# A change to a kernel

A Trainium2 kernel in raw Bass for eight cores. Each change is traced through the code before it is run; then its result is given, and at the end why.

## The inputs

From the reference program:

~~~python
kernel_name = 'mk_seq_preln_d1_jaxref_2048_523892'
def setup_inputs(seed: int = 0):
    np.random.seed(seed)
    _w = jnp.asarray
    def _L0_attn_setup():
        import jax, jax.numpy as jnp
        import numpy as np
        DIM = 2048
        N_HEAD = 16
        HEAD_DIM = DIM // N_HEAD
        key = jax.random.key(seed)
        k1, k2, k3 = jax.random.split(key, 3)
        B, N = (8, 4096)
        x = jax.random.normal(k1, (B, N, DIM), dtype=jnp.float32)
        w_qkv = jax.random.normal(k2, (3 * DIM, DIM), dtype=jnp.float32) * DIM ** (-0.5)
        w_proj = jax.random.normal(k3, (DIM, DIM), dtype=jnp.float32) * DIM ** (-0.5)
        return {'x': x, 'w_qkv': w_qkv, 'w_proj': w_proj}
    _L0_attn_in = _L0_attn_setup()
    def _L0_ffn_setup():
        import jax, jax.numpy as jnp
        import numpy as np
        LHS_BITS = 8
        RHS_BITS = 8
        def fake_quant(x, bits, axes):
            qmax = 2.0 ** (bits - 1) - 1.0
            amax = jnp.max(jnp.abs(x), axis=axes, keepdims=True)
            scale = jnp.where(amax > 0, amax / qmax, jnp.ones_like(amax))
            q = jnp.clip(jnp.round(x / scale), -qmax, qmax) * scale
            return x + jax.lax.stop_gradient(q - x)
        key = jax.random.key(seed)
        k1, k2, k3 = jax.random.split(key, 3)
        B, S, D, F = (4, 2048, 2048, 2048)
        x = jax.random.normal(k1, (B, S, D), dtype=jnp.float32)
        kernel = jax.random.normal(k2, (D, F), dtype=jnp.float32) * (1.0 / np.sqrt(D))
        bias = jax.random.normal(k3, (F,), dtype=jnp.float32) * 0.02
        return {'x': x, 'kernel': kernel, 'bias': bias}
    _L0_ffn_in = _L0_ffn_setup()
    _d = {
        "L0_attn_x": _L0_attn_in["x"],
        "L0_attn_w_qkv": _L0_attn_in["w_qkv"],
        "L0_attn_w_proj": _L0_attn_in["w_proj"],
        "L0_ffn_kernel": _L0_ffn_in["kernel"],
        "L0_ffn_bias": _L0_ffn_in["bias"],
    }
    _x0 = _d["L0_attn_x"]
    _d["L0_attn_x"] = jax.random.normal(jax.random.fold_in(jax.random.key(seed), 1), (1, 8192, 2048), dtype=_x0.dtype)
    del _x0
    return _d
~~~

## The kernel

This version passes the check below.

~~~python
import numpy as np
import ml_dtypes
import concourse.bass as bass
import concourse.mybir as mybir
from concourse.bass_utils import run_bass_kernel_spmd
BF = ml_dtypes.bfloat16
F32 = mybir.dt.float32
BF16 = mybir.dt.bfloat16
AF = mybir.ActivationFunctionType
ALU = mybir.AluOpType
AX = mybir.AxisListType
NL, D, H, HD, E = 1024, 2048, 16, 128, 6144
NT, NC, NE, NG = 8, 16, 48, 32
SCALE = float(HD) ** -0.5
EPS = 1e-5
GUARD = 1e-30
Q = 1.0 / 127.0
MAGIC = 12582912.0
NW = 6
HEADE = 4
TAILE = NW
PREP0 = 10
JOBS = ([(e, 0) for e in range(HEADE)] + [(e, 1) for e in range(HEADE)]
        + [(e, h) for e in range(HEADE, NE - TAILE) for h in range(2)]
        + [(e, 0) for e in range(NE - TAILE, NE)]
        + [(e, 1) for e in range(NE - TAILE, NE)])
NJ = len(JOBS)
JIDX = {jb: j for j, jb in enumerate(JOBS)}
NQ = NJ - TAILE
P0 = TAILE
Y0 = P0 + 32
NS = Y0 + 32
def _qbank(j):
    if j >= NQ:
        return (j - NQ) % 2
    return j % 5 if j < NQ - 10 else j % 3
QBANK = [_qbank(j) for j in range(NJ)]
QPREV = [max([i for i in range(j) if QBANK[i] == QBANK[j]], default=None)
         for j in range(NJ)]
def build_program():
    nc = bass.Bass("TRN2", target_bir_lowering=False)
    d_xatt = nc.dram_tensor("x_att", [NL, D], F32, kind="ExternalInput").ap()
    d_xres = nc.dram_tensor("x_res", [NL, D], F32, kind="ExternalInput").ap()
    d_wqkv = nc.dram_tensor("wqkv", [128 * NE, D], F32, kind="ExternalInput").ap()
    d_wp = nc.dram_tensor("wp", [512, 8192], F32, kind="ExternalInput").ap()
    d_wkT = nc.dram_tensor("wkT", [D, D], F32, kind="ExternalInput").ap()
    d_bias = nc.dram_tensor("bias", [1, D], F32, kind="ExternalInput").ap()
    d_ident = nc.dram_tensor("ident", [128, 128], BF16, kind="ExternalInput").ap()
    d_neg = nc.dram_tensor("neg", [128, 128], BF16, kind="ExternalInput").ap()
    d_out = nc.dram_tensor("out", [NL, D], F32, kind="ExternalOutput").ap()
    d_kq = nc.dram_tensor("kq_spill", [512, 8192], BF16).ap()
    d_bq = nc.dram_tensor("bq_spill", [1, D], F32).ap()
    BASE = 16640
    def A(name, shape, dt, offset):
        return nc.alloc_sbuf_tensor_at(name, shape, dt, offset=BASE + offset)
    aT = A("aT", [128, 16384], BF16, offset=0)
    qT = A("qT", [128, 16384], BF16, offset=32768)
    kT = A("kT", [128, 16384], BF16, offset=65536)
    vT = A("vT", [128, 16384], BF16, offset=98304)
    wpq = [A(f"wpq{u}", [128, 8192], BF16,
             offset=(131072 + 16384 * u) if u < 3 else 0) for u in range(4)]
    wqb = [A(f"wqb{i}", [128, 2048], BF16, offset=180224 + 4096 * i)
           for i in range(NW)]
    Ebuf = [A(f"Ebuf{i}", [128, 512], BF16, offset=204800 + 1024 * i)
            for i in range(2)]
    aTT = [A(f"aTT{i}", [128, 512], BF16, offset=206848 + 1024 * i)
           for i in range(2)]
    V8 = [A(f"V8{i}", [128, 512], BF16, offset=208896 + 1024 * i)
          for i in range(2)]
    ident = A("ident", [128, 128], BF16, offset=210944)
    neg = A("neg", [128, 128], BF16, offset=211200)
    cols = A("cols", [128, 312], F32, offset=211456)
    xbuf = [A(f"xbuf{t}", [128, 2048], F32,
              offset=(131072 + 8192 * t) if t < 6 else (65536 + 8192 * (t - 6)))
            for t in range(NT)]
    abuf = [A(f"abuf{i}", [128, 2048], BF16, offset=81920 + 4096 * i)
            for i in range(4)]
    wkf = [A(f"wkf{i}", [128, 2048], F32, offset=98304 + 8192 * i)
           for i in range(2)]
    kqr = [A(f"kqr{i}", [128, 2048], BF16, offset=114688 + 4096 * i)
           for i in range(2)]
    kqt = [A(f"kqt{i}", [128, 2048], BF16, offset=122880 + 4096 * i)
           for i in range(2)]
    sT = qT
    xqT = A("xqT", [128, 16384], BF16, offset=32768)
    xr = A("xr", [128, 16384], F32, offset=65536)
    kq = [A(f"kq{u}", [128, 8192], BF16,
            offset=16384 if u == 0 else 131072 + 16384 * (u - 1))
          for u in range(4)]
    zb = [A(f"zb{i}", [128, 2048], F32, offset=180224 + 8192 * i)
          for i in range(2)]
    qx = A("qx", [128, 2048], BF16, offset=196608)
    bqb = A("bqb", [128, 2048], F32, offset=202752)
    tt = [A(f"tt{i}", [128, 2048], F32, offset=8192 * i) for i in range(2)]
    def cc(i, n=1):
        return cols[:, i:i + n]
    C_BN = [0, 24]
    C_BN2 = [48, 72]
    C_MV = [96 + 2 * t for t in range(8)]
    C_RS = [112 + t for t in range(8)]
    C_NB = [120 + t for t in range(8)]
    C_KA = [128 + i for i in range(2)]
    C_KS = [130 + i for i in range(17)]
    C_KR = [147 + i for i in range(17)]
    C_NM = [164, 168]
    C_NBX = [172, 176]
    C_DEN = [180, 184]
    C_RD = [188, 192]
    C_MV2 = [196 + 2 * t for t in range(8)]
    C_NMU = [212 + t for t in range(8)]
    C_RS2 = [220 + t for t in range(8)]
    C_AM = [228 + t for t in range(8)]
    C_SC = [236 + t for t in range(8)]
    C_RR = [244 + t for t in range(8)]
    C_SX = [252 + t for t in range(8)]
    C_YM = [260 + 4 * i for i in range(2)]
    C_SY = [268 + t for t in range(8)]
    C_RY = [276 + t for t in range(8)]
    C_EPS = 284
    pF = [nc.alloc_psum_tensor(f"pF{i}", [128, 512], F32) for i in range(5)]
    pH = [nc.alloc_psum_tensor(f"pH{i}", [128, 1024], BF16) for i in range(3)]
    sems, cnt = {}, {}
    def S_(name):
        if name not in sems:
            sems[name] = nc.semaphore(name).__enter__()
            cnt[name] = 0
        return sems[name]
    def inc(instr, name, k=1):
        h = S_(name)
        instr.then_inc(h, k)
        cnt[name] += k
        return (name, cnt[name])
    def wt(eng, handle):
        eng.wait_ge(S_(handle[0]), handle[1])
    def xr_half(b, h):
        c0 = 8192 * h + 1024 * b
        return xr[:, c0:c0 + 1024]
    def xr_quarter(b, u):
        c0 = 8192 * (u // 2) + 1024 * b + 512 * (u % 2)
        return xr[:, c0:c0 + 512]
    def xr_tile(b):
        return xr.rearrange("p (h b c) -> p b h c", h=2, b=8)[:, b, :, :]
    def halves(tile):
        return tile.rearrange("p (h c) -> p h c", h=2)
    def qkv_dst(e, h):
        T = (qT, kT, vT)[e // 16]
        return T.rearrange("p (x i t) -> p i x t", x=128, i=16, t=8)[
            :, e % 16, 64 * h:64 * h + 64, :]
    def qkv_src(j):
        return pF[QBANK[j]][:, :].rearrange("p (x t) -> p x t", x=64, t=8)
    def at_dst(t, hb):
        return aT.rearrange("p (c n) -> p c n", c=NC)[
            :, 8 * hb:8 * hb + 8, 128 * t:128 * (t + 1)]
    def wait_job_evac(eng, j):
        if j % 2 == 0:
            eng.wait_ge(S_("qEvV"), j // 2 + 1)
        else:
            eng.wait_ge(S_("qEvS"), j // 2 + 1)
    def wait_half_evac(eng, i, semV, semS):
        if i % 2 == 0:
            eng.wait_ge(S_(semV), i // 2 + 1)
        else:
            eng.wait_ge(S_(semS), i // 2 + 1)
    with nc.Block() as blk:
        @blk.sync
        def _(sync):
            inc(sync.dma_start(ident[:, :], d_ident[:, :]), "cL", 16)
            inc(sync.dma_start(neg[:, :], d_neg[:, :]), "cL", 16)
            for t in range(NT):
                inc(sync.dma_start(xbuf[t][:, :],
                                   d_xatt[128 * t:128 * (t + 1), :]),
                    f"xL{t}", 16)
            sync.wait_ge(S_("qMM"), 3)
            inc(sync.dma_start(wkf[1][:, :], d_bias.partition_broadcast(128)),
                "bL", 16)
            inc(sync.dma_start(wkf[0][:, :], d_wkT[0:128, :]), "kL0", 16)
            sync.wait_ge(S_("bQ"), 1)
            inc(sync.dma_start(d_bq[:, :], wkf[1][0:1, :]), "bSt", 16)
            sync.wait_ge(S_("bSt"), 16)
            inc(sync.dma_start(wkf[1][:, :], d_wkT[128:256, :]), "kL1", 16)
            for ft in range(NC):
                if ft + 2 < NC:
                    sync.wait_ge(S_("kQ"), ft + 1)
                    inc(sync.dma_start(
                        wkf[ft % 2][:, :],
                        d_wkT[128 * (ft + 2):128 * (ft + 3), :]),
                        f"kL{ft % 2}", 16)
                sync.wait_ge(S_("kEvV"), ft + 1)
                sync.wait_ge(S_("kEvS"), ft + 1)
                u, f4 = ft // 4, ft % 4
                inc(sync.dma_start(
                    d_kq[128 * u:128 * (u + 1), 2048 * f4:2048 * (f4 + 1)],
                    kqt[ft % 2][:, :]), f"kSt{ft % 2}", 16)
            sync.wait_ge(S_("kSt0"), 128)
            sync.wait_ge(S_("kSt1"), 128)
            sync.wait_ge(S_("qMM"), NJ)
            for b in range(NT):
                sync.wait_ge(S_("tS"), 4 * b + 4)
                sync.wait_ge(S_("tV"), 4 * b + 4)
                inc(sync.dma_start(
                    xr_tile(b), d_xres[128 * b:128 * (b + 1), :].rearrange(
                        "p (h c) -> p h c", h=2)), f"xrL{b}", 16)
                if b == 1:
                    inc(sync.dma_start(kq[0][:, :], d_kq[0:128, :]), "kqL0", 16)
            sync.wait_ge(S_("tO"), NG)
            inc(sync.dma_start(bqb[:, :], d_bq.partition_broadcast(128)),
                "bqL", 16)
            for u in range(1, 4):
                sync.wait_ge(S_("pMM"), 28 + u)
                inc(sync.dma_start(kq[u][:, :], d_kq[128 * u:128 * (u + 1), :]),
                    f"kqL{u}", 16)
            for k in range(NT - 1):
                sync.wait_ge(S_("yR"), k + 1)
                inc(sync.dma_start(
                    d_out[128 * k:128 * (k + 1), :].rearrange(
                        "p (h c) -> p h c", h=2), xr_tile(k)), "oS", 16)
            k = NT - 1
            for h in range(2):
                sync.wait_ge(S_("yRh"), h + 1)
                inc(sync.dma_start(
                    d_out[128 * k:128 * (k + 1), 1024 * h:1024 * (h + 1)],
                    xr_half(k, h)), "oS", 16)
            sync.wait_ge(S_("oS"), 16 * (NT + 1))
        @blk.gpsimd
        def _(g):
            def wq_load(e):
                inc(g.dma_start(wqb[e % NW][:, :],
                                d_wqkv[128 * e:128 * (e + 1), :]),
                    f"wL{e % NW}", 16)
            def wp_load(u, i):
                inc(g.dma_start(wpq[u][:, 2048 * i:2048 * (i + 1)],
                                d_wp[128 * u:128 * (u + 1),
                                     2048 * i:2048 * (i + 1)]),
                    f"wpL{u}", 16)
            for e in range(NE):
                if e == 0:
                    g.wait_ge(S_("xL2"), 16)
                elif e == 1:
                    g.wait_ge(S_("xL3"), 16)
                if e >= NW:
                    g.wait_ge(S_("qMM"), JIDX[(e - NW, 1)] + 1)
                wq_load(e)
                if e >= 12 and e % 2 == 0 and (e - 12) // 2 < 12:
                    n = (e - 12) // 2
                    wp_load(n // 4, n % 4)
            g.wait_ge(S_("qMM"), NJ)
            for i in range(4):
                wp_load(3, i)
        @blk.scalar
        def _(s):
            def norm(t):
                s.wait_ge(S_("aVar"), t + 1)
                h = inc(s.activation(cc(C_RS[t]), cc(C_MV[t] + 1), AF.Ln,
                                     bias=cc(C_EPS)), "sS")
                wt(s, h)
                h = inc(s.activation(cc(C_RS[t]), cc(C_RS[t]), AF.Exp,
                                     scale=-0.5), "sS")
                wt(s, h)
                s.wait_ge(S_("aMu"), t + 1)
                h = inc(s.mul(cc(C_NB[t]), cc(C_NB[t]), cc(C_RS[t])), "sS")
                wt(s, h)
                if t >= 4:
                    s.wait_ge(S_("aT"), 2 * (t - 3))
                inc(s.activation(abuf[t % 4][:, :], xbuf[t][:, :], AF.Identity,
                                 bias=cc(C_NB[t]), scale=cc(C_RS[t])), "aN")
            def at_evac(t):
                s.wait_ge(S_("aT"), 2 * t + 2)
                src = pH[(2 * t + 1) % 3][:, :].rearrange("p (c n) -> p c n", c=8)
                inc(s.copy(at_dst(t, 1), src), "aEvS")
            def q_evac(j):
                e, h = JOBS[j]
                s.wait_ge(S_("qMM"), j + 1)
                if e == 32:
                    s.wait_ge(S_("kSt0"), 128)
                    s.wait_ge(S_("kSt1"), 128)
                inc(s.copy(qkv_dst(e, h), qkv_src(j)), "qEvS")
            def k_round(ft):
                s.wait_ge(S_("kSc"), ft + 1)
                inc(s.activation(wkf[ft % 2][:, :], wkf[ft % 2][:, :], AF.Copy,
                                 bias=MAGIC, scale=cc(C_KR[ft])), "kZ")
            def k_evac(ft):
                i = 16 + 2 * ft + 1
                s.wait_ge(S_("kT"), 2 * ft + 2)
                if ft >= 2:
                    s.wait_ge(S_(f"kSt{ft % 2}"), 16 * (ft // 2))
                inc(s.copy(kqt[ft % 2][:, 1024:2048], pH[i % 3][:, :]), "kEvS")
            def exps(g):
                s.wait_ge(S_("vMx"), g + 1)
                if g >= 2:
                    s.wait_ge(S_("tA"), g - 1)
                for j in range(4):
                    cs = slice(128 * j, 128 * (j + 1))
                    i = s.activation(Ebuf[g % 2][:, cs], pF[3 + g % 2][:, cs],
                                     AF.Exp, bias=cc(C_NBX[g % 2] + j),
                                     scale=SCALE,
                                     accum_out=cc(C_DEN[g % 2] + j))
                inc(i, "sEx")
            def att_evac(g):
                s.wait_ge(S_("tA"), g + 1)
                if g >= 2:
                    s.wait_ge(S_("tO"), g - 1)
                inc(s.copy(aTT[g % 2][:, :], pH[g % 2][:, 512:1024]), "sAT")
            def st_evac(g):
                s.wait_ge(S_("tO"), g + 1)
                inc(s.copy(sT[:, 512 * g:512 * (g + 1)], pF[2][:, :]), "sSt")
            def l_center(b):
                s.wait_ge(S_("lMu"), b + 1)
                if b >= 2:
                    s.wait_ge(S_("lQ"), b - 1)
                inc(s.activation(halves(zb[b % 2]), xr_tile(b), AF.Identity,
                                 bias=cc(C_NMU[b])), "lC")
                h = inc(s.activation(cc(C_RS2[b]), cc(C_MV2[b] + 1), AF.Ln,
                                     bias=cc(C_EPS)), "sS")
                wt(s, h)
                inc(s.activation(cc(C_RS2[b]), cc(C_RS2[b]), AF.Exp,
                                 scale=-0.5), "lRs")
            def l_round(b):
                s.wait_ge(S_("lR"), b + 1)
                inc(s.activation(zb[b % 2][:, :], zb[b % 2][:, :], AF.Copy,
                                 bias=MAGIC, scale=cc(C_RR[b])), "lZ")
            def l_evac(b, hb):
                s.wait_ge(S_("lT"), 2 * b + hb + 1)
                c0 = 2048 * b + 1024 * hb
                inc(s.copy(xqT[:, c0:c0 + 1024], pH[2][:, :]), "lEv")
            def y_round(k):
                s.wait_ge(S_("yS"), k + 1)
                inc(s.activation(tt[k % 2][:, :], tt[k % 2][:, :], AF.Copy,
                                 bias=MAGIC, scale=cc(C_RY[k])), "yZ")
            s.wait_ge(S_("aVar0"), 1)
            for t in range(NT):
                norm(t)
                if t >= 1:
                    at_evac(t - 1)
            at_evac(NT - 1)
            for j in range(NQ):
                if j % 2 == 1:
                    q_evac(j)
                ft, ph = (j - PREP0) // 3, (j - PREP0) % 3
                if ph == 1 and 0 <= ft < NC:
                    k_round(ft)
                if ph == 1 and 0 <= ft - 1 < NC:
                    k_evac(ft - 1)
            for sl in range(NS + 2):
                if sl >= 2 and sl - 2 < NG:
                    st_evac(sl - 2)
                if 1 <= sl <= TAILE and (NQ + sl - 1) % 2 == 1:
                    q_evac(NQ + sl - 1)
                if sl < NG:
                    exps(sl)
                if 1 <= sl and sl - 1 < NG:
                    att_evac(sl - 1)
                r = sl - P0 - 5
                if r >= 0 and r % 4 == 0 and r // 4 < NT:
                    l_center(r // 4)
                if r >= 1 and (r - 1) % 4 == 0 and (r - 1) // 4 < NT:
                    l_round((r - 1) // 4)
                if r >= 3 and (r - 3) % 4 == 0 and (r - 3) // 4 < NT:
                    l_evac((r - 3) // 4, 0)
                if r >= 4 and (r - 4) % 4 == 0 and (r - 4) // 4 < NT:
                    l_evac((r - 4) // 4, 1)
                r = sl - Y0 - 5
                if r >= 0 and r % 4 == 0 and r // 4 < NT - 1:
                    y_round(r // 4)
            k = NT - 1
            s.wait_ge(S_("yS"), NT)
            for h in range(2):
                cs = slice(1024 * h, 1024 * (h + 1))
                inc(s.activation(tt[k % 2][:, cs], tt[k % 2][:, cs], AF.Copy,
                                 bias=MAGIC, scale=cc(C_RY[k])), "yZ")
        @blk.vector
        def _(v):
            def stats(t):
                v.wait_ge(S_(f"xL{t}"), 16)
                c0 = C_BN[t % 2]
                for q4 in range(4):
                    h = inc(v.bn_stats(cc(c0 + 6 * q4, 6),
                                       xbuf[t][:, 512 * q4:512 * (q4 + 1)]),
                            "vS")
                wt(v, h)
                h = inc(v.bn_aggr(cc(C_MV[t], 2), cc(c0, 24)), "aVar")
                wt(v, h)
                inc(v.tensor_scalar(cc(C_NB[t]), cc(C_MV[t]), -1.0, None,
                                    ALU.mult), "aMu")
            def at_evac(t):
                v.wait_ge(S_("aT"), 2 * t + 1)
                src = pH[(2 * t) % 3][:, :].rearrange("p (c n) -> p c n", c=8)
                inc(v.tensor_copy(at_dst(t, 0), src), "aEvV")
            def q_evac(j):
                e, h = JOBS[j]
                v.wait_ge(S_("qMM"), j + 1)
                if e == 32:
                    v.wait_ge(S_("kSt0"), 128)
                    v.wait_ge(S_("kSt1"), 128)
                inc(v.tensor_copy(qkv_dst(e, h), qkv_src(j)), "qEvV")
            def scale_of(amax, sc, rc, name):
                h = inc(v.tensor_scalar(sc, amax, Q, GUARD, ALU.mult, ALU.max),
                        "vS")
                wt(v, h)
                return inc(v.reciprocal(rc, sc), name)
            def bias_quant():
                v.wait_ge(S_("bL"), 16)
                h = inc(v.reduce_max(cc(C_KA[1]), wkf[1][:, :], AX.X,
                                     apply_absolute_value=True), "vS")
                wt(v, h)
                h = scale_of(cc(C_KA[1]), cc(C_KS[16]), cc(C_KR[16]), "vS")
                wt(v, h)
                h = inc(v.tensor_scalar(wkf[1][:, :], wkf[1][:, :],
                                        cc(C_KR[16]), MAGIC, ALU.mult, ALU.add),
                        "vS")
                wt(v, h)
                inc(v.tensor_scalar(wkf[1][:, :], wkf[1][:, :], MAGIC,
                                    cc(C_KS[16]), ALU.subtract, ALU.mult), "bQ")
            def k_scale(ft):
                v.wait_ge(S_(f"kL{ft % 2}"), 16 * (ft // 2 + 1))
                h = inc(v.reduce_max(cc(C_KA[ft % 2]), wkf[ft % 2][:, :], AX.X,
                                     apply_absolute_value=True), "vS")
                wt(v, h)
                scale_of(cc(C_KA[ft % 2]), cc(C_KS[ft]), cc(C_KR[ft]), "kSc")
            def k_quant(ft):
                v.wait_ge(S_("kZ"), ft + 1)
                if ft >= 2:
                    v.wait_ge(S_("kT"), 2 * ft - 2)
                inc(v.tensor_scalar(kqr[ft % 2][:, :], wkf[ft % 2][:, :], MAGIC,
                                    cc(C_KS[ft]), ALU.subtract, ALU.mult), "kQ")
            def k_evac(ft):
                i = 16 + 2 * ft
                v.wait_ge(S_("kT"), 2 * ft + 1)
                if ft >= 2:
                    v.wait_ge(S_(f"kSt{ft % 2}"), 16 * (ft // 2))
                inc(v.tensor_copy(kqt[ft % 2][:, 0:1024], pH[i % 3][:, :]),
                    "kEvV")
            def row_max(g):
                v.wait_ge(S_("tS"), g + 1)
                h = inc(v.tensor_reduce(
                    cc(C_NM[g % 2], 4),
                    pF[3 + g % 2].rearrange("p (j n) -> p j n", j=4), AX.X,
                    ALU.max, negate=True), "vS")
                wt(v, h)
                inc(v.tensor_scalar(cc(C_NBX[g % 2], 4), cc(C_NM[g % 2], 4),
                                    SCALE, None, ALU.mult), "vMx")
            def v8_evac(g):
                v.wait_ge(S_("tV"), g + 1)
                if g >= 2:
                    v.wait_ge(S_("tO"), g - 1)
                inc(v.tensor_copy(V8[g % 2][:, :], pH[g % 2][:, 0:512]), "vV8")
            def a_norm(g):
                v.wait_ge(S_("sEx"), g + 1)
                h = inc(v.reciprocal(cc(C_RD[g % 2], 4), cc(C_DEN[g % 2], 4)),
                        "vS")
                wt(v, h)
                e3 = Ebuf[g % 2].rearrange("p (j n) -> p j n", j=4)
                rb = cc(C_RD[g % 2], 4).unsqueeze(2).broadcast_to([128, 4, 128])
                inc(v.tensor_tensor(e3, e3, rb, ALU.mult), "vNm")
            def p_evac(b, u):
                v.wait_ge(S_("pMM"), 4 * b + u + 1)
                if u == 0:
                    v.wait_ge(S_(f"xrL{b}"), 16)
                xq4 = xr_quarter(b, u)
                h = inc(v.tensor_tensor(xq4, pF[(P0 + 4 * b + u) % 2][:, :], xq4,
                                        ALU.add), "pEv")
                wt(v, h)
                return inc(v.bn_stats(cc(C_BN2[b % 2] + 6 * u, 6), xq4), "vS")
            def l_mean(b, h):
                wt(v, h)
                h = inc(v.bn_aggr(cc(C_MV2[b], 2), cc(C_BN2[b % 2], 24)), "vS")
                wt(v, h)
                inc(v.tensor_scalar(cc(C_NMU[b]), cc(C_MV2[b]), -1.0, None,
                                    ALU.mult), "lMu")
            def l_scale(b):
                v.wait_ge(S_("lC"), b + 1)
                h = inc(v.reduce_max(cc(C_AM[b]), zb[b % 2][:, :], AX.X,
                                     apply_absolute_value=True), "vS")
                wt(v, h)
                scale_of(cc(C_AM[b]), cc(C_SC[b]), cc(C_RR[b]), "lR")
                v.wait_ge(S_("lRs"), b + 1)
                inc(v.tensor_tensor(cc(C_SX[b]), cc(C_SC[b]), cc(C_RS2[b]),
                                    ALU.mult), "lSx")
            def l_quant(b):
                v.wait_ge(S_("lZ"), b + 1)
                if b >= 1:
                    v.wait_ge(S_("lT"), 2 * b)
                inc(v.tensor_scalar(qx[:, :], zb[b % 2][:, :], MAGIC, None,
                                    ALU.subtract), "lQ")
            def y_evac(k, u):
                v.wait_ge(S_("yMM"), 4 * k + u + 1)
                if u == 0:
                    v.wait_ge(S_("lSx"), k + 1)
                if k == 0 and u == 0:
                    v.wait_ge(S_("bqL"), 16)
                cs = slice(512 * u, 512 * (u + 1))
                return inc(v.scalar_tensor_tensor(
                    tt[k % 2][:, cs], pF[(4 * k + u) % 4][:, :], cc(C_SX[k]),
                    bqb[:, cs], ALU.mult, ALU.add), "yEv")
            def y_scale(k, h):
                wt(v, h)
                h = inc(v.reduce_max(cc(C_YM[k % 2]), tt[k % 2][:, :], AX.X),
                        "vS")
                wt(v, h)
                scale_of(cc(C_YM[k % 2]), cc(C_SY[k]), cc(C_RY[k]), "yS")
            def y_clamp(k):
                v.wait_ge(S_("yZ"), k + 1)
                return inc(v.tensor_scalar(tt[k % 2][:, :], tt[k % 2][:, :],
                                           MAGIC, MAGIC, ALU.max, ALU.subtract),
                           "vS")
            def y_add(k, h):
                wt(v, h)
                inc(v.scalar_tensor_tensor(xr_tile(k), halves(tt[k % 2]),
                                           cc(C_SY[k]), xr_tile(k), ALU.mult,
                                           ALU.add), "yR")
            inc(v.memset(cc(C_EPS), EPS), "aVar0")
            stats(0)
            for t in range(1, NT):
                stats(t)
                at_evac(t - 1)
            at_evac(NT - 1)
            for j in range(NQ):
                if j % 2 == 0:
                    q_evac(j)
                if j == PREP0 - 4:
                    bias_quant()
                ft, ph = (j - PREP0) // 3, (j - PREP0) % 3
                if ph == 0 and 0 <= ft < NC:
                    k_scale(ft)
                if ph == 0 and 0 <= ft - 1 < NC:
                    k_evac(ft - 1)
                if ph == 2 and 0 <= ft < NC:
                    k_quant(ft)
            h_bn, h_cl = None, None
            for sl in range(NS + 1):
                if sl < NG:
                    row_max(sl)
                f = sl - 1
                if 0 <= f < TAILE and (NQ + f) % 2 == 0:
                    q_evac(NQ + f)
                if P0 <= f < Y0:
                    b, u = (f - P0) // 4, (f - P0) % 4
                    h_bn = p_evac(b, u)
                    if u == 3:
                        l_mean(b, h_bn)
                if Y0 <= f:
                    k, u = (f - Y0) // 4, (f - Y0) % 4
                    h_ev = y_evac(k, u)
                    if u == 3 and k < NT - 1:
                        y_scale(k, h_ev)
                    if k == NT - 1 and u >= 1:
                        if u == 1:
                            wt(v, h_ev)
                            h_y0 = inc(v.reduce_max(
                                cc(C_YM[k % 2] + 1), tt[k % 2][:, 0:1024], AX.X),
                                "vS")
                        if u == 2:
                            wt(v, h_ev)
                            h_y1 = inc(v.reduce_max(
                                cc(C_YM[k % 2] + 2), tt[k % 2][:, 1024:1536],
                                AX.X), "vS")
                if sl < NG:
                    v8_evac(sl)
                    a_norm(sl)
                r = sl - P0 - 5
                if r >= 0 and r % 4 == 0 and r // 4 < NT:
                    l_scale(r // 4)
                if r >= 2 and (r - 2) % 4 == 0 and (r - 2) // 4 < NT:
                    l_quant((r - 2) // 4)
                r = sl - Y0 - 6
                if r >= 0 and r % 4 == 0 and r // 4 < NT - 1:
                    h_cl = y_clamp(r // 4)
                if r >= 1 and (r - 1) % 4 == 0 and (r - 1) // 4 < NT - 1:
                    y_add((r - 1) // 4, h_cl)
            k = NT - 1
            wt(v, h_ev)
            h_y2 = inc(v.reduce_max(cc(C_YM[k % 2] + 3), tt[k % 2][:, 1536:2048],
                                    AX.X), "vS")
            wt(v, h_y2)
            h = inc(v.reduce_max(cc(C_YM[k % 2]), cc(C_YM[k % 2] + 1, 3), AX.X),
                    "vS")
            wt(v, h)
            scale_of(cc(C_YM[k % 2]), cc(C_SY[k]), cc(C_RY[k]), "yS")
            for h2 in range(2):
                cs = slice(1024 * h2, 1024 * (h2 + 1))
                v.wait_ge(S_("yZ"), k + 1 + h2)
                h = inc(v.tensor_scalar(tt[k % 2][:, cs], tt[k % 2][:, cs],
                                        MAGIC, MAGIC, ALU.max, ALU.subtract),
                        "vS")
                wt(v, h)
                inc(v.scalar_tensor_tensor(xr_half(k, h2), tt[k % 2][:, cs],
                                           cc(C_SY[k]), xr_half(k, h2), ALU.mult,
                                           ALU.add), "yRh")
        @blk.tensor
        def _(tn):
            def a_transpose(t):
                tn.wait_ge(S_("aN"), t + 1)
                for hb in range(2):
                    i = 2 * t + hb
                    if i >= 3:
                        wait_half_evac(tn, i - 3, "aEvV", "aEvS")
                    for j in range(8):
                        c = 8 * hb + j
                        tr = tn.transpose(pH[i % 3][:, 128 * j:128 * (j + 1)],
                                          abuf[t % 4][:, 128 * c:128 * (c + 1)],
                                          ident[:, :])
                    inc(tr, "aT")
            def q_part(j, c0, c1):
                e, h = JOBS[j]
                if c0 == 0:
                    if h == 0:
                        tn.wait_ge(S_(f"wL{e % NW}"), 16 * (e // NW + 1))
                    if QPREV[j] is not None:
                        wait_job_evac(tn, QPREV[j])
                for c in range(c0, c1):
                    mm = tn.matmul(pF[QBANK[j]][:, :],
                                   wqb[e % NW][:, 128 * c:128 * (c + 1)],
                                   aT[:, 1024 * c + 512 * h:
                                      1024 * c + 512 * (h + 1)],
                                   start=(c == 0), stop=(c == NC - 1))
                if c1 == NC:
                    inc(mm, "qMM")
            def k_transpose(ft):
                tn.wait_ge(S_("kQ"), ft + 1)
                for hb in range(2):
                    i = 16 + 2 * ft + hb
                    if i - 3 < 16:
                        wait_half_evac(tn, i - 3, "aEvV", "aEvS")
                    else:
                        wait_half_evac(tn, i - 19, "kEvV", "kEvS")
                    for j in range(8):
                        c = 8 * hb + j
                        tr = tn.transpose(pH[i % 3][:, 128 * j:128 * (j + 1)],
                                          kqr[ft % 2][:, 128 * c:128 * (c + 1)],
                                          ident[:, :])
                    inc(tr, "kT")
            def scores(g):
                if g == 0:
                    tn.wait_ge(S_("qEvV"), NQ // 2)
                    tn.wait_ge(S_("qEvS"), NQ // 2)
                if g == 16:
                    tn.wait_ge(S_("qEvV"), NJ // 2)
                    tn.wait_ge(S_("qEvS"), NJ // 2)
                if g >= 2:
                    tn.wait_ge(S_("sEx"), g - 1)
                for j in range(4):
                    out = pF[3 + g % 2][:, 128 * j:128 * (j + 1)]
                    c0 = 512 * g + 128 * j
                    tn.matmul(out, ident[:, :], neg[:, :], start=True, stop=False)
                    mm = tn.matmul(out, qT[:, c0:c0 + 128], kT[:, c0:c0 + 128],
                                   start=False, stop=True)
                inc(mm, "tS")
            def v_transpose(g):
                if g == 0:
                    tn.wait_ge(S_("kEvV"), NC)
                    tn.wait_ge(S_("kEvS"), NC)
                if g >= 2:
                    tn.wait_ge(S_("vV8"), g - 1)
                for j in range(4):
                    c0 = 512 * g + 128 * j
                    tr = tn.transpose(pH[g % 2][:, 128 * j:128 * (j + 1)],
                                      vT[:, c0:c0 + 128], ident[:, :])
                inc(tr, "tV")
            def a_transp(g):
                tn.wait_ge(S_("vNm"), g + 1)
                if g >= 2:
                    tn.wait_ge(S_("sAT"), g - 1)
                for j in range(4):
                    tr = tn.transpose(pH[g % 2][:, 512 + 128 * j:640 + 128 * j],
                                      Ebuf[g % 2][:, 128 * j:128 * (j + 1)],
                                      ident[:, :])
                inc(tr, "tA")
            def av(g):
                tn.wait_ge(S_("sAT"), g + 1)
                tn.wait_ge(S_("vV8"), g + 1)
                if g >= 1:
                    tn.wait_ge(S_("sSt"), g)
                for j in range(4):
                    cs = slice(128 * j, 128 * (j + 1))
                    mm = tn.matmul(pF[2][:, cs], V8[g % 2][:, cs],
                                   aTT[g % 2][:, cs], start=True, stop=True)
                inc(mm, "tO")
            def p_part(b, u, c0, c1):
                f = P0 + 4 * b + u
                if c0 == 0:
                    if u == 0:
                        tn.wait_ge(S_("sSt"), 4 * b + 4)
                    if b == 0:
                        tn.wait_ge(S_(f"wpL{u}"), 64)
                    if f - 2 < P0:
                        wait_job_evac(tn, NQ + f - 2)
                    else:
                        tn.wait_ge(S_("pEv"), f - 2 - P0 + 1)
                for m in range(c0, c1):
                    mm = tn.matmul(pF[f % 2][:, :],
                                   sT[:, 2048 * b + 128 * m:
                                      2048 * b + 128 * (m + 1)],
                                   wpq[u][:, 512 * m:512 * (m + 1)],
                                   start=(m == 0), stop=(m == NC - 1))
                if c1 == NC:
                    inc(mm, "pMM")
            def l_transpose(b, hb):
                if hb == 0:
                    tn.wait_ge(S_("lQ"), b + 1)
                if b + hb > 0:
                    tn.wait_ge(S_("lEv"), 2 * b + hb)
                for j in range(8):
                    c = 8 * hb + j
                    tr = tn.transpose(pH[2][:, 128 * j:128 * (j + 1)],
                                      qx[:, 128 * c:128 * (c + 1)], ident[:, :])
                inc(tr, "lT")
            def y_part(k, u, c0, c1):
                y = 4 * k + u
                if c0 == 0:
                    if u == 0:
                        tn.wait_ge(S_("lEv"), 2 * k + 2)
                    if k == 0:
                        tn.wait_ge(S_(f"kqL{u}"), 16)
                    if y == 0:
                        tn.wait_ge(S_("pEv"), 32)
                        tn.wait_ge(S_("sSt"), NG)
                        tn.wait_ge(S_("sEx"), NG)
                    if y >= 4:
                        tn.wait_ge(S_("yEv"), y - 3)
                w = kq[u].rearrange("p (f c n) -> p c f n", f=4, c=NC, n=128)
                for c in range(c0, c1):
                    mm = tn.matmul(pF[y % 4][:, :],
                                   xqT[:, 2048 * k + 128 * c:
                                       2048 * k + 128 * (c + 1)],
                                   w[:, c, :, :],
                                   start=(c == 0), stop=(c == NC - 1))
                if c1 == NC:
                    inc(mm, "yMM")
            tn.wait_ge(S_("cL"), 32)
            for t in range(4):
                a_transpose(t)
            tn.wait_ge(S_("aEvV"), 4)
            tn.wait_ge(S_("aEvS"), 4)
            for j in range(NQ):
                if j == HEADE:
                    tn.wait_ge(S_("aEvV"), NT)
                    tn.wait_ge(S_("aEvS"), NT)
                q_part(j, 0, NC)
                if j < HEADE:
                    a_transpose(4 + j)
                ft, ph = (j - PREP0) // 3, (j - PREP0) % 3
                if ph == 0 and 0 <= ft - 1 < NC:
                    k_transpose(ft - 1)
            for sl in range(NS):
                if sl < NG:
                    scores(sl)
                for half in range(2):
                    c0, c1 = 8 * half, 8 * half + 8
                    if sl < P0:
                        q_part(NQ + sl, c0, c1)
                    elif sl < Y0:
                        p_part((sl - P0) // 4, (sl - P0) % 4, c0, c1)
                    else:
                        y_part((sl - Y0) // 4, (sl - Y0) % 4, c0, c1)
                    if half == 0 and sl < NG:
                        v_transpose(sl)
                    if half == 0 and 1 <= sl <= NG:
                        a_transp(sl - 1)
                    if half == 1 and 1 <= sl <= NG:
                        av(sl - 1)
                    r = sl - P0 - 7
                    if half == 1 and r >= 0 and r % 4 == 0 and r // 4 < NT:
                        l_transpose(r // 4, 0)
                    if (half == 1 and r >= 1 and (r - 1) % 4 == 0
                            and (r - 1) // 4 < NT):
                        l_transpose((r - 1) // 4, 1)
    return nc
_CACHE = {}
def _host_inputs(L0_attn_x, L0_attn_w_qkv, L0_attn_w_proj, L0_ffn_kernel,
                 L0_ffn_bias):
    x = np.ascontiguousarray(np.asarray(L0_attn_x, dtype=np.float32)[0])
    Wqkv = np.asarray(L0_attn_w_qkv, dtype=np.float32)
    Wqkv = np.ascontiguousarray(
        Wqkv.reshape(NE, 128, NC, 128).transpose(0, 3, 2, 1)).reshape(128 * NE, D)
    Wp = np.asarray(L0_attn_w_proj, dtype=np.float32).reshape(4, 512, NC, 128)
    Wp = np.ascontiguousarray(Wp.transpose(0, 3, 2, 1)).reshape(512, 8192)
    WkT = np.ascontiguousarray(np.asarray(L0_ffn_kernel, dtype=np.float32).T)
    biasr = np.ascontiguousarray(
        np.asarray(L0_ffn_bias, dtype=np.float32).reshape(1, D))
    ident = np.eye(128, dtype=np.float32).astype(BF)
    m = np.full((128, 128), -1e30, dtype=np.float32)
    for t in range(8):
        m[t::8, t::8] = 0.0
    neg = m.astype(BF)
    a8 = np.arange(8)
    a16 = np.arange(16)
    toks = (128 * a8[:, None, None] + a16[None, :, None]
            + 16 * a8[None, None, :]).reshape(-1)
    in_maps, rows_all = [], []
    for k in range(8):
        rows = (a16[None, :, None] * 512 + 64 * k + 8 * a8[:, None, None]
                + a8[None, None, :]).reshape(-1)
        rows_all.append(rows)
        in_maps.append({
            "x_att": np.ascontiguousarray(x[1024 * k + toks]),
            "x_res": np.ascontiguousarray(x[rows]),
            "wqkv": Wqkv, "wp": Wp, "wkT": WkT, "bias": biasr,
            "ident": ident, "neg": neg,
        })
    return in_maps, rows_all
def kernel(L0_attn_x, L0_attn_w_qkv, L0_attn_w_proj, L0_ffn_kernel, L0_ffn_bias):
    in_maps, rows_all = _host_inputs(L0_attn_x, L0_attn_w_qkv, L0_attn_w_proj,
                                     L0_ffn_kernel, L0_ffn_bias)
    if "p" not in _CACHE:
        _CACHE["p"] = build_program()
    res = run_bass_kernel_spmd(_CACHE["p"], in_maps, core_ids=list(range(8)))
    out = np.empty((1, 8192, 2048), dtype=np.float32)
    for k in range(8):
        out[0, rows_all[k]] = res.results[k]["out"]
    return out
~~~

## The check

Each version is built for the chip and then run in the instruction-level simulator with its race detector on. The run must end, and the outputs must be finite and agree with the reference within bounds. A version can fail by a data race, a semaphore race, a deadlock, NaN or inf, wrong values, a read of memory that it has not written, or a refusal by the build. The simulator fills memory that was never written with NaN and refuses most reads of bytes that still belong to an earlier tile.

## Change 1, to the kernel above

~~~diff
--- before.py
+++ after.py
@@ -117,6 +117,7 @@
     C_SY = [268 + t for t in range(8)]
     C_RY = [276 + t for t in range(8)]
     C_EPS = 284
+    C_NMG = 286
     pF = [nc.alloc_psum_tensor(f"pF{i}", [128, 512], F32) for i in range(5)]
     pH = [nc.alloc_psum_tensor(f"pH{i}", [128, 1024], BF16) for i in range(3)]
     sems, cnt = {}, {}
@@ -132,9 +133,6 @@
         return (name, cnt[name])
     def wt(eng, handle):
         eng.wait_ge(S_(handle[0]), handle[1])
-    def xr_half(b, h):
-        c0 = 8192 * h + 1024 * b
-        return xr[:, c0:c0 + 1024]
     def xr_quarter(b, u):
         c0 = 8192 * (u // 2) + 1024 * b + 512 * (u % 2)
         return xr[:, c0:c0 + 512]
@@ -149,8 +147,9 @@
     def qkv_src(j):
         return pF[QBANK[j]][:, :].rearrange("p (x t) -> p x t", x=64, t=8)
     def at_dst(t, hb):
-        return aT.rearrange("p (c n) -> p c n", c=NC)[
-            :, 8 * hb:8 * hb + 8, 128 * t:128 * (t + 1)]
+        n0 = 128 * (t % 4)
+        return aT.rearrange("p (h c n) -> p h c n", h=2, c=NC)[
+            :, t // 4, 8 * hb:8 * hb + 8, n0:n0 + 128]
     def wait_job_evac(eng, j):
         if j % 2 == 0:
             eng.wait_ge(S_("qEvV"), j // 2 + 1)
@@ -193,14 +192,14 @@
                     kqt[ft % 2][:, :]), f"kSt{ft % 2}", 16)
             sync.wait_ge(S_("kSt0"), 128)
             sync.wait_ge(S_("kSt1"), 128)
-            sync.wait_ge(S_("qMM"), NJ)
             for b in range(NT):
                 sync.wait_ge(S_("tS"), 4 * b + 4)
                 sync.wait_ge(S_("tV"), 4 * b + 4)
                 inc(sync.dma_start(
                     xr_tile(b), d_xres[128 * b:128 * (b + 1), :].rearrange(
                         "p (h c) -> p h c", h=2)), f"xrL{b}", 16)
-                if b == 1:
+                if b == 2:
+                    sync.wait_ge(S_("qMM"), NJ)
                     inc(sync.dma_start(kq[0][:, :], d_kq[0:128, :]), "kqL0", 16)
             sync.wait_ge(S_("tO"), NG)
             inc(sync.dma_start(bqb[:, :], d_bq.partition_broadcast(128)),
@@ -215,12 +214,12 @@
                     d_out[128 * k:128 * (k + 1), :].rearrange(
                         "p (h c) -> p h c", h=2), xr_tile(k)), "oS", 16)
             k = NT - 1
-            for h in range(2):
-                sync.wait_ge(S_("yRh"), h + 1)
+            for i, u in enumerate((3, 2, 0, 1)):
+                sync.wait_ge(S_("yRq"), i + 1)
                 inc(sync.dma_start(
-                    d_out[128 * k:128 * (k + 1), 1024 * h:1024 * (h + 1)],
-                    xr_half(k, h)), "oS", 16)
-            sync.wait_ge(S_("oS"), 16 * (NT + 1))
+                    d_out[128 * k:128 * (k + 1), 512 * u:512 * (u + 1)],
+                    xr_quarter(k, u)), "oS", 16)
+            sync.wait_ge(S_("oS"), 16 * (NT + 3))
         @blk.gpsimd
         def _(g):
             def wq_load(e):
@@ -240,10 +239,9 @@
                 if e >= NW:
                     g.wait_ge(S_("qMM"), JIDX[(e - NW, 1)] + 1)
                 wq_load(e)
-                if e >= 12 and e % 2 == 0 and (e - 12) // 2 < 12:
-                    n = (e - 12) // 2
-                    wp_load(n // 4, n % 4)
-            g.wait_ge(S_("qMM"), NJ)
+                if 33 <= e < 45:
+                    wp_load((e - 33) // 4, (e - 33) % 4)
+            g.wait_ge(S_("qMM"), NQ)
             for i in range(4):
                 wp_load(3, i)
         @blk.scalar
@@ -299,7 +297,7 @@
                 s.wait_ge(S_("tA"), g + 1)
                 if g >= 2:
                     s.wait_ge(S_("tO"), g - 1)
-                inc(s.copy(aTT[g % 2][:, :], pH[g % 2][:, 512:1024]), "sAT")
+                inc(s.copy(aTT[g % 2][:, :], pH[1][:, 0:512]), "sAT")
             def st_evac(g):
                 s.wait_ge(S_("tO"), g + 1)
                 inc(s.copy(sT[:, 512 * g:512 * (g + 1)], pF[2][:, :]), "sSt")
@@ -327,6 +325,7 @@
                 inc(s.activation(tt[k % 2][:, :], tt[k % 2][:, :], AF.Copy,
                                  bias=MAGIC, scale=cc(C_RY[k])), "yZ")
             s.wait_ge(S_("aVar0"), 1)
+            inc(s.activation(cc(C_EPS + 1), cc(C_EPS), AF.Ln), "sS")
             for t in range(NT):
                 norm(t)
                 if t >= 1:
@@ -341,8 +340,8 @@
                 if ph == 1 and 0 <= ft - 1 < NC:
                     k_evac(ft - 1)
             for sl in range(NS + 2):
-                if sl >= 2 and sl - 2 < NG:
-                    st_evac(sl - 2)
+                if sl >= 3 and sl - 3 < NG:
+                    st_evac(sl - 3)
                 if 1 <= sl <= TAILE and (NQ + sl - 1) % 2 == 1:
                     q_evac(NQ + sl - 1)
                 if sl < NG:
@@ -362,11 +361,15 @@
                 if r >= 0 and r % 4 == 0 and r // 4 < NT - 1:
                     y_round(r // 4)
             k = NT - 1
+            s.wait_ge(S_("vNmg"), 1)
             s.wait_ge(S_("yS"), NT)
-            for h in range(2):
-                cs = slice(1024 * h, 1024 * (h + 1))
-                inc(s.activation(tt[k % 2][:, cs], tt[k % 2][:, cs], AF.Copy,
-                                 bias=MAGIC, scale=cc(C_RY[k])), "yZ")
+            for u in range(2):
+                cs = slice(512 * u, 512 * (u + 1))
+                h = inc(s.activation(tt[k % 2][:, cs], tt[k % 2][:, cs], AF.Copy,
+                                     bias=MAGIC, scale=cc(C_RY[k])), "sS")
+                wt(s, h)
+                inc(s.activation(tt[k % 2][:, cs], tt[k % 2][:, cs], AF.Relu,
+                                 bias=cc(C_NMG)), "yQ")
         @blk.vector
         def _(v):
             def stats(t):
@@ -442,7 +445,7 @@
                 v.wait_ge(S_("tV"), g + 1)
                 if g >= 2:
                     v.wait_ge(S_("tO"), g - 1)
-                inc(v.tensor_copy(V8[g % 2][:, :], pH[g % 2][:, 0:512]), "vV8")
+                inc(v.tensor_copy(V8[g % 2][:, :], pH[0][:, 0:512]), "vV8")
             def a_norm(g):
                 v.wait_ge(S_("sEx"), g + 1)
                 h = inc(v.reciprocal(cc(C_RD[g % 2], 4), cc(C_DEN[g % 2], 4)),
@@ -508,6 +511,7 @@
                                            cc(C_SY[k]), xr_tile(k), ALU.mult,
                                            ALU.add), "yR")
             inc(v.memset(cc(C_EPS), EPS), "aVar0")
+            inc(v.memset(cc(C_NMG), -MAGIC), "vNmg")
             stats(0)
             for t in range(1, NT):
                 stats(t)
@@ -553,8 +557,9 @@
                             h_y1 = inc(v.reduce_max(
                                 cc(C_YM[k % 2] + 2), tt[k % 2][:, 1024:1536],
                                 AX.X), "vS")
+                if 1 <= sl <= NG:
+                    v8_evac(sl - 1)
                 if sl < NG:
-                    v8_evac(sl)
                     a_norm(sl)
                 r = sl - P0 - 5
                 if r >= 0 and r % 4 == 0 and r // 4 < NT:
@@ -574,17 +579,22 @@
             h = inc(v.reduce_max(cc(C_YM[k % 2]), cc(C_YM[k % 2] + 1, 3), AX.X),
                     "vS")
             wt(v, h)
-            scale_of(cc(C_YM[k % 2]), cc(C_SY[k]), cc(C_RY[k]), "yS")
-            for h2 in range(2):
-                cs = slice(1024 * h2, 1024 * (h2 + 1))
-                v.wait_ge(S_("yZ"), k + 1 + h2)
-                h = inc(v.tensor_scalar(tt[k % 2][:, cs], tt[k % 2][:, cs],
-                                        MAGIC, MAGIC, ALU.max, ALU.subtract),
-                        "vS")
-                wt(v, h)
-                inc(v.scalar_tensor_tensor(xr_half(k, h2), tt[k % 2][:, cs],
-                                           cc(C_SY[k]), xr_half(k, h2), ALU.mult,
-                                           ALU.add), "yRh")
+            wt(v, scale_of(cc(C_YM[k % 2]), cc(C_SY[k]), cc(C_RY[k]), "yS"))
+            for u in (3, 2, 0, 1):
+                cs = slice(512 * u, 512 * (u + 1))
+                tu = tt[k % 2][:, cs]
+                if u >= 2:
+                    h = inc(v.tensor_scalar(tu, tu, cc(C_RY[k]), MAGIC, ALU.mult,
+                                            ALU.add), "vS")
+                    wt(v, h)
+                    h = inc(v.tensor_scalar(tu, tu, MAGIC, MAGIC, ALU.max,
+                                            ALU.subtract), "vS")
+                    wt(v, h)
+                else:
+                    v.wait_ge(S_("yQ"), u + 1)
+                xq4 = xr_quarter(k, u)
+                inc(v.scalar_tensor_tensor(xq4, tu, cc(C_SY[k]), xq4, ALU.mult,
+                                           ALU.add), "yRq")
         @blk.tensor
         def _(tn):
             def a_transpose(t):
@@ -609,8 +619,8 @@
                 for c in range(c0, c1):
                     mm = tn.matmul(pF[QBANK[j]][:, :],
                                    wqb[e % NW][:, 128 * c:128 * (c + 1)],
-                                   aT[:, 1024 * c + 512 * h:
-                                      1024 * c + 512 * (h + 1)],
+                                   aT[:, 8192 * h + 512 * c:
+                                      8192 * h + 512 * (c + 1)],
                                    start=(c == 0), stop=(c == NC - 1))
                 if c1 == NC:
                     inc(mm, "qMM")
@@ -648,19 +658,19 @@
                 if g == 0:
                     tn.wait_ge(S_("kEvV"), NC)
                     tn.wait_ge(S_("kEvS"), NC)
-                if g >= 2:
-                    tn.wait_ge(S_("vV8"), g - 1)
+                if g >= 1:
+                    tn.wait_ge(S_("vV8"), g)
                 for j in range(4):
                     c0 = 512 * g + 128 * j
-                    tr = tn.transpose(pH[g % 2][:, 128 * j:128 * (j + 1)],
+                    tr = tn.transpose(pH[0][:, 128 * j:128 * (j + 1)],
                                       vT[:, c0:c0 + 128], ident[:, :])
                 inc(tr, "tV")
             def a_transp(g):
                 tn.wait_ge(S_("vNm"), g + 1)
-                if g >= 2:
-                    tn.wait_ge(S_("sAT"), g - 1)
+                if g >= 1:
+                    tn.wait_ge(S_("sAT"), g)
                 for j in range(4):
-                    tr = tn.transpose(pH[g % 2][:, 512 + 128 * j:640 + 128 * j],
+                    tr = tn.transpose(pH[1][:, 128 * j:128 * (j + 1)],
                                       Ebuf[g % 2][:, 128 * j:128 * (j + 1)],
                                       ident[:, :])
                 inc(tr, "tA")
@@ -678,7 +688,7 @@
                 f = P0 + 4 * b + u
                 if c0 == 0:
                     if u == 0:
-                        tn.wait_ge(S_("sSt"), 4 * b + 4)
+                        tn.wait_ge(S_("sSt"), 4 * b + 3)
                     if b == 0:
                         tn.wait_ge(S_(f"wpL{u}"), 64)
                     if f - 2 < P0:
@@ -686,6 +696,8 @@
                     else:
                         tn.wait_ge(S_("pEv"), f - 2 - P0 + 1)
                 for m in range(c0, c1):
+                    if u == 0 and m == 12:
+                        tn.wait_ge(S_("sSt"), 4 * b + 4)
                     mm = tn.matmul(pF[f % 2][:, :],
                                    sT[:, 2048 * b + 128 * m:
                                       2048 * b + 128 * (m + 1)],
@@ -751,12 +763,11 @@
                         p_part((sl - P0) // 4, (sl - P0) % 4, c0, c1)
                     else:
                         y_part((sl - Y0) // 4, (sl - Y0) % 4, c0, c1)
-                    if half == 0 and sl < NG:
-                        v_transpose(sl)
                     if half == 0 and 1 <= sl <= NG:
+                        v_transpose(sl - 1)
                         a_transp(sl - 1)
-                    if half == 1 and 1 <= sl <= NG:
-                        av(sl - 1)
+                    if half == 1 and 2 <= sl <= NG + 1:
+                        av(sl - 2)
                     r = sl - P0 - 7
                     if half == 1 and r >= 0 and r % 4 == 0 and r // 4 < NT:
                         l_transpose(r // 4, 0)
~~~

### Trace

1. Hunks in order.
 - `C_NMG = 286`: a new column of `cols`.
 - `xr_half` is removed.
 - `at_dst` and the q matmul: aT laid out as (h c n).
 - Sync: `qMM >= NJ` moves from before the xr loop to `b == 2`, ahead of the kq[0] load.
 - Sync tail: four quarter stores on `yRq`, with oS total 16*(NT+3).
 - GpSimd: wp loads at e 33..44, and wpq[3] after `qMM >= NQ`.
 - Scalar: `att_evac` reads pH[1][0:512]; a warm Ln writes column 285; `st_evac` is at slot g+3; the tail uses Relu, `vNmg` and `yQ`.
 - Vector: `v8_evac` reads pH[0] in slot g+1; a memset writes C_NMG; the tail runs by quarters.
 - Tensor: V transposes go to pH[0] in slot g+1, A transposes to pH[1], av(g) to slot g+2; p_part has split sSt waits.

2. Columns. C_RY ends at 283, C_EPS is 284, the warm Ln writes 285 and C_NMG is 286, all below 312. The Ln reads 284 after `s.wait_ge(S_("aVar0"), 1)`. Ln(1e-5) is finite and nothing reads the result. It adds one to sS; norm(0) waits for count 2, taken from `cnt`, and both increments come from ScalarE. The wait can only be met by both.

3. aT layout. Tile t=0 writes columns 512c..512c+127. Tile t=3 writes 512c+384..511, and t=4 writes 8192+512c on. The matmul reads 8192h+512c for 512 columns, so h=0 takes tiles 0..3 and h=1 takes tiles 4..7, the same tokens as before. Jobs 0..3 are h=0 behind `aEvV`/`aEvS >= 4`; j=4 waits for NT. Writes of tiles 4..7 go to bytes 16384 and up, away from those reads.

4. Does wpq[3] land on live aT? It covers bytes 0..16383, exactly the h=0 half. Of 96 jobs, NQ=90, and jobs 90..95 are (42..47, 1). Count 90 on qMM means that every h=0 job is done, since matmuls complete in order as the Trainium skill's TensorE page states. The tail reads only bytes 16384..32767. kq[0] covers that upper half, and its load waits `qMM >= NJ` at b==2. The regions are disjoint or ordered.

5. The early xr loads: can xr tile 0 overwrite something that tail jobs still touch? Tile b covers kT bytes 4096b..4096b+4095 and the same span of vT, i.e. columns 2048b..2048b+2047, groups 4b..4b+3. `tS >= 4b+4` and `tV >= 4b+4` cover the reads. The remaining writers are tail evacuations with h=1: x 64..127, vT columns 8192 and up. Tiles b=0..3 end at column 8191. Tile 4 needs tS>=20, and scores(16) waits `qEvV` and `qEvS` at 48, all evacuations. Writers of the lower half are ordered by scores(0), which waits for 45 each. kqt, which lies in vT's upper half, is drained by the kept kSt waits. This closes by address for 0..3 and by scores(16) for 4..7.

6. wp loads. e=33..44 gives (e-33)//4 = 0,1,2, with four parts each, so wpL0..2 reach 64. The remaining four go to wpL3. The xbuf readers underneath finished long before qMM for e=27. p_part(0,3) waits `wpL3 >= 64`; GpSimd needs only qMM 90, so there is no cycle.

7. PSUM pH. The first v_transpose(0), now in slot 1, waits kEvV/kEvS = 16, and a_transp(0) follows it on TensorE. v_transpose(g) waits `vV8 >= g`, so the read of pH[0] for g-1 is done. a_transp(g) waits `sAT >= g`, so ScalarE's read of pH[1] is done. Is any bank shared by two engines at once? pH[0] is TensorE and VectorE, handed over by tV and vV8; pH[1] is TensorE and ScalarE, by tA and sAT; pH[2] belongs to the l stage. Each handover is a completion increment.

8. SBUF double buffers. V8[g%2] is rewritten after `tO >= g-1`, i.e. av(g-2). aTT has the same wait, and Ebuf waits `tA >= g-1`. av(g) waits `sAT >= g+1`, `vV8 >= g+1` and `sSt >= g`. With g=1 in slot 3, these are av's own operands and pF[2] free after st_evac(0). DEN slots are covered because tA g-1 implies vNm g-1.

9. Deadlock trace, slot sl=10 (b=1, u=0).
 - TensorE: scores(10) needs sEx 9. p_part waits sSt>=7: st_evac(6) is in scalar slot 9 and needs av(6) from tensor slot 8. pEv>=3 is p_evac for f=8 in vector slot 9.
 - v_transpose(9) needs vV8 9 from vector slot 9. a_transp(9) needs vNm 10 (vector slot 9) and sAT 9 (scalar slot 9).
 - Second half at m=12: sSt>=8 is st_evac(7), first in scalar slot 10, needing av(7) from tensor slot 9. av(8) needs sAT 9, vV8 9 and sSt 8. All are reachable.
 - VectorE slot 10: v8_evac(9) needs tV 10 from the first half of tensor slot 10, which needs nothing from after it. a_norm(10) needs exps(10), which needs row_max(10) and tA 9.

10. Ends. Slot 0 has only scores(0) and job 90. Slot 1 runs v_transpose(0) and a_transp(0); slot 2 runs av(0). Slot 32 runs transposes(31) and av(30); slot 33 runs av(31). v8_evac(31) is in vector slot 32. st_evac(31) is in scalar slot 34, within NS+2=72, and p_part(7,0) in slot 34 waits for 32 at m=12. Sync's tile 7 needs tV 32 at slot 32, and p_evac needs it in vector slot 35. The l stage: l_transpose(b,0) waits lQ from vector slot 4b+13 in its own second half, and the vector slot needs only the first half. There is no cycle.

11. Split sSt wait: does m=0..11 read only evacuated groups? Columns 2048b..2048b+1535 are groups 4b..4b+2, covered by 4b+3. m=12 starts at 2048b+1536 = 512(4b+3), covered by 4b+4. y==0 still waits sSt 32 before reusing pF[2], and sEx 32 for pF[3].

12. Output tail. yS reaches 8 through seven y_scale calls and this one. VectorE waits on it before reading C_RY and C_SY. u=3,2: multiply, add MAGIC, max, subtract, each waited. u=0,1: ScalarE does Copy+MAGIC, waits, then Relu with bias column 286 holding -MAGIC, ordered by `vNmg`. max(z,MAGIC)-MAGIC equals Relu(z-MAGIC), an exact difference. yQ reaches 1 then 2, matching u+1. The quarters are disjoint. Earlier reduce_max reads of tt were waited before yS. yZ stays at 7, and y_clamp(6) needs 7.

13. Stores. xr_quarter(7,u) holds output columns 512u..512u+511. The order (3,2,0,1) matches on both sides, with yRq 1..4. oS total: 7+4=11 DMAs, 176 = 16*(8+3). `yRh` and `xr_half` have no user left. Operands are SBUF fp32 and legal for their engines.

14. Weighing. No step produced a fault. The riskiest new access is the xr load of tiles 0..3 beside tail evacuations into vT. It closes by `64 * h:64 * h + 64` in qkv_dst with h=1, and by scores(16)'s waits for later tiles. The next is wpq[3] over aT's lower half, closed by the new layout and `qMM >= NQ`. The forecast is that the version passes.

Verdict before the run: it passes the check (chance of passing: 93 in 100).

### Result

The version passed the check. It also gave the right result on a Trainium2 chip.

## Why change 1 passed

A near version failed with a data race:

~~~text
PsumBankConflict: PSUM bank conflict (core 0): DVE READ(pH0) and the earlier PE WRITE(pH0) both use PSUM bank 5, partitions 0-31, and nothing orders them: the earlier instruction is PE instruction #1872 and engine DVE is only synchronized with PE instructions through #1868.
Prior Instruction I-4347 :  PE Matmult out=[dt.bfloat16@pH0_set+896:[[1024, 128], [1, 128]]] in=[dt.bfloat16@ident_63_set:[[128, 128], [1, 128]], dt.bfloat16@Ebuf0_57_set+384:[[512, 128], [1, 128]]] start_tensor_calc=True stop_tensor_calc=True is_transpose=True tile_size=(128, 128) tile_position=(0, 0)  update:S[tA]++1
[cut]
~~~

From that version to this one:

~~~diff
--- before.py
+++ after.py
@@ -298,5 +298,5 @@
                 if g >= 2:
                     s.wait_ge(S_("tO"), g - 1)
-                inc(s.copy(aTT[g % 2][:, :], pH[g % 2][:, 512:1024]), "sAT")
+                inc(s.copy(aTT[g % 2][:, :], pH[1][:, 0:512]), "sAT")
             def st_evac(g):
                 s.wait_ge(S_("tO"), g + 1)
@@ -446,5 +446,5 @@
                 if g >= 2:
                     v.wait_ge(S_("tO"), g - 1)
-                inc(v.tensor_copy(V8[g % 2][:, :], pH[g % 2][:, 0:512]), "vV8")
+                inc(v.tensor_copy(V8[g % 2][:, :], pH[0][:, 0:512]), "vV8")
             def a_norm(g):
                 v.wait_ge(S_("sEx"), g + 1)
@@ -580,5 +580,5 @@
                     "vS")
             wt(v, h)
-            scale_of(cc(C_YM[k % 2]), cc(C_SY[k]), cc(C_RY[k]), "yS")
+            wt(v, scale_of(cc(C_YM[k % 2]), cc(C_SY[k]), cc(C_RY[k]), "yS"))
             for u in (3, 2, 0, 1):
                 cs = slice(512 * u, 512 * (u + 1))
@@ -659,17 +659,17 @@
                     tn.wait_ge(S_("kEvV"), NC)
                     tn.wait_ge(S_("kEvS"), NC)
-                if g >= 2:
-                    tn.wait_ge(S_("vV8"), g - 1)
+                if g >= 1:
+                    tn.wait_ge(S_("vV8"), g)
                 for j in range(4):
                     c0 = 512 * g + 128 * j
-                    tr = tn.transpose(pH[g % 2][:, 128 * j:128 * (j + 1)],
+                    tr = tn.transpose(pH[0][:, 128 * j:128 * (j + 1)],
                                       vT[:, c0:c0 + 128], ident[:, :])
                 inc(tr, "tV")
             def a_transp(g):
                 tn.wait_ge(S_("vNm"), g + 1)
-                if g >= 2:
-                    tn.wait_ge(S_("sAT"), g - 1)
+                if g >= 1:
+                    tn.wait_ge(S_("sAT"), g)
                 for j in range(4):
-                    tr = tn.transpose(pH[g % 2][:, 512 + 128 * j:640 + 128 * j],
+                    tr = tn.transpose(pH[1][:, 128 * j:128 * (j + 1)],
                                       Ebuf[g % 2][:, 128 * j:128 * (j + 1)],
                                       ident[:, :])
~~~

The change moves `v_transpose` and `a_transp` of one group next to each other, and moves `v8_evac(sl - 1)` behind the `a_norm` of its own group, issued one slot earlier. In the starting kernel both products shared `pH[g % 2]`. What protected them was VectorE order: `v8_evac(sl)` stood before `a_norm(sl)`, so `tn.wait_ge(S_("vNm"), g + 1)` also implied that V8 had been evacuated. After the move, vNm no longer implies that.

The near version kept the shared bank. Its message names PE writing `pH0_set+896`, which is 512 + 128*3, the last transpose of `a_transp`, updating tA. DVE reads pH0 while synchronized only through #1868, and 1872 - 1868 = 4 is the group's four transposes. The DVE reader is `v8_evac` of that group: it is the only VectorE instruction that reads `pH[0]` in the slot loop, and for the PE writes it waits only for tV, which the last V transpose, #1868, raises.

Here V uses `pH[0][:, 0:512]` and A uses `pH[1][:, 0:512]`, so A's writes miss VectorE's bank. With one bank each, reuse needs `vV8 >= g` and `sAT >= g`, and both waits are present. The diff's remaining line, `wt(v, scale_of(...))`, orders VectorE's own reads of C_RY in the tail and has no part in the conflict that the message reports. The deciding rule is the PSUM page's, and the message applies it: two engines on one bank and quadrant must be ordered, even at disjoint columns.

The trace in hindsight. Step 7 decided it: it pairs pH[0] with tV and vV8, and pH[1] with tA and sAT. It does not say that the moved `v8_evac` took away what vNm used to imply, which is the gap that the split closes. Step 14 ranked the xr loads first instead; that closure is sound too. The pass leaves no race or deadlock in the slot schedule of steps 9 and 10, and the chip run gave the right result.

To carry over. When a PSUM evacuation moves past another instruction on its engine, check whether a wait on that other instruction's semaphore was also ordering the bank's next writer, and count disjoint columns of one bank as the same bank.
